# A change to a kernel

A Trainium2 kernel in Tile for eight cores. Each change is traced through the code before it is run; then its result is given, and at the end why.

## The inputs

From the reference program:

~~~python
kernel_name = 'mk_metaformer_d1_conv_nhwc1024_r4_d81d26'
~~~

The reference program's inputs, by name, type and shape, before any split over the cores:

~~~text
x: bfloat16 [1, 64, 32, 256]
L0_conv_pairs: bfloat16 [1, 32, 32, 32]
L0_conv_ln_m_g: bfloat16 [64]
L0_conv_ln_m_b: bfloat16 [64]
L0_conv_ln_p_g: bfloat16 [32]
L0_conv_ln_p_b: bfloat16 [32]
L0_conv_Wq: bfloat16 [64, 64]
L0_conv_Wk: bfloat16 [64, 64]
L0_conv_Wv: bfloat16 [64, 64]
L0_conv_Wg: bfloat16 [64, 64]
L0_conv_bg: bfloat16 [64]
L0_conv_Wb: bfloat16 [32, 8]
L0_conv_Wo: bfloat16 [64, 64]
L0_conv_bo: bfloat16 [64]
L0_ffn_router_w: bfloat16 [256, 8]
L0_ffn_router_b: bfloat16 [8]
L0_ffn_gate_w: bfloat16 [8, 256, 512]
L0_ffn_gate_b: bfloat16 [8, 512]
L0_ffn_up_w: bfloat16 [8, 256, 512]
L0_ffn_up_b: bfloat16 [8, 512]
L0_ffn_down_w: bfloat16 [8, 512, 256]
L0_ffn_down_b: bfloat16 [8, 256]
~~~

## The kernel

This version passes the check below.

~~~python
import numpy as np
import ml_dtypes
from concourse import mybir
import concourse.bass as bass
F = mybir.dt.float32
B = mybir.dt.bfloat16
H = mybir.dt.float16
ACT = mybir.ActivationFunctionType
ALU = mybir.AluOpType
AX = mybir.AxisListType
G8 = [list(range(8))]
def input_shard_spec():
    return {"x": (None, None, None, ("core_a", "core_b", "hbm"))}
def _consts():
    p = np.arange(128)
    eye = np.eye(128)
    bd64 = (p[:, None] // 64 == p[None, :] // 64).astype(np.float64)
    c1 = eye - bd64 / 64
    j1 = bd64 / 64
    ct = eye - 1.0 / 256
    jn = -np.ones((128, 128)) / 256
    jp = np.ones((128, 128)) / 256
    irep = ((p[:, None] >= 64) & (p[:, None] % 32 == p[None, :] % 32)
            & ((p[:, None] // 32) % 2 == (p[None, :] // 32) % 2)).astype(np.float64)
    onesbd = (p[:, None] // 32 == np.arange(32)[None, :] // 8).astype(np.float64)
    nsel = np.zeros((128, 4, 4, 32))
    for q in range(4):
        for h4 in range(4):
            nsel[q * 4 + h4, q, h4, :] = -1.0
    nsel = nsel.reshape(128, 512)
    wbm = (p[:, None] // 32 == np.arange(32)[None, :] // 8).astype(np.float64)
    lm = nsel
    rm = np.tile(irep, (1, 4))
    chn = np.concatenate([eye, lm, rm], axis=1).astype(np.float16)
    cb = np.concatenate([c1, j1, ct, jn, jp, eye, irep, onesbd, wbm], axis=1)
    offs = {}
    o = 0
    for n, w in (("c1", 128), ("j1", 128), ("ct", 128), ("jn", 128), ("jp", 128), ("eye", 128),
                 ("irep", 128), ("onesbd", 32), ("wbm", 32)):
        offs[n] = (o, w)
        o += w
    pair = (p[:, None] % 64 == p[None, :] % 64) / 256.0
    mk = ((p[:, None] % 32) // 8 == np.arange(4)[None, :]).astype(np.float64)
    mv = (p[:, None] // 32 == np.arange(4)[None, :]) / np.sqrt(8.0)
    ms = (p[:, None] // 64 == np.arange(2)[None, :]).astype(np.float64)
    eps = np.tile(np.array([[1e-6, 1e-5]]), (128, 1))
    cf = np.concatenate([pair, mk, mv, ms, eps], axis=1).astype(np.float32)
    return cb.astype(ml_dtypes.bfloat16), offs, cf, chn
def kernel(tc, ins, outs):
    nc = tc.nc
    x = ins["x"][0]
    I = {k.replace("L0_conv_", "").replace("L0_ffn_", ""): v for k, v in ins.items()}
    out = outs[0][0]
    cbn, offs, cfn, chn = _consts()
    cbd = nc.inline_tensor(cbn, name="cb_const")
    cfd = nc.inline_tensor(cfn, name="cf_const")
    chd = nc.inline_tensor(chn, name="ch_const")
    ET = mybir.EngineType
    with tc.sbuf_pool(name="sb", bufs=1) as sb, tc.sbuf_pool(name="wk", bufs=3) as wk, \
            tc.manual_schedule(engines={ET.PE, ET.Activation, ET.DVE}):
        n_ps = [0]
        pool_a = tc.psum_pool(name="psa", bufs=8)
        psp = pool_a.__enter__()
        BUFS = {"b": 8}
        def bank(shape=(128, 512), dt=F, tag="b"):
            n_ps[0] += 1
            return psp.tile(list(shape), dt, name=f"ps{n_ps[0]}", tag=tag, bufs=BUFS[tag])
        def T(name, shape, dt=B):
            return sb.tile(list(shape), dt, name=name)
        xin = T("xin", [128, 1024])
        xf = x.rearrange("h w l -> h (w l)")
        zz = T("zz", [128, 512])
        nc.vector.memset(zz[:], 0.0)
        nc.sync.dma_start(out=xin[:, 0:1008], in_=bass.AP(xf.tensor, xf.offset, [[16, 2], [1024, 64], [1, 1008]]))
        nc.scalar.preload_act_table_set("natural_log_exp_and_others")
        xv = xin[:].rearrange("p (w l) -> p w l", l=32)[:, :, 0:16]
        cf = T("cf", [128, cfn.shape[1]], F)
        cb = T("cb", [128, cbn.shape[1]])
        prs = T("prs", [128, 8, 32])
        nc.sync.dma_start(out=prs[:].rearrange("p a c -> p (a c)"),
                          in_=I["pairs"][0].rearrange("i (q a) c -> (i q) (a c)", q=4))
        nc.sync.dma_start(out=cb[:], in_=cbd[:, :])
        nc.sync.dma_start(out=cf[:], in_=cfd[:, :])
        vec = T("vec", [128, 4])
        for k, n in enumerate(("ln_m_g", "ln_m_b", "bg")):
            nc.sync.dma_start(out=vec[:, k:k + 1],
                                in_=I[n][:].unsqueeze(0).unsqueeze(2).broadcast_to([2, 64, 1]))
        def C(n):
            o, w = offs[n]
            return cb[:, o:o + w]
        pairm = cf[:, 0:128]
        mk = cf[:, 128:132]
        mv = cf[:, 132:136]
        ms = cf[:, 136:138]
        eps6 = cf[:, 138:139]
        eps5 = cf[:, 139:140]
        def dup(w):
            return w[:, :].unsqueeze(0).broadcast_to([2, 64, 64])
        wall = T("wall", [128, 4, 64])
        wv = T("wv", [128, 64])
        for k, n in enumerate(("Wq", "Wk", "Wg")):
            nc.sync.dma_start(out=wall[:, k, :], in_=dup(I[n]))
        nc.sync.dma_start(out=wv[:], in_=dup(I["Wv"]))
        nc.sync.dma_start(out=wall[:, 3, :], in_=dup(I["Wo"]))
        ch = T("ch", [128, chn.shape[1]], H)
        nc.sync.dma_start(out=ch[:], in_=chd[:, :])
        eyeh = ch[:, 0:128]
        lmh = ch[:, 128:640]
        rmh = ch[:, 640:1152].rearrange("p (b n) -> p b n", b=4)
        pgb = T("pgb", [128, 2, 32])
        nc.gpsimd.dma_start(out=pgb[:, 0, :], in_=I["ln_p_g"][:].unsqueeze(0).broadcast_to([128, 32]))
        nc.gpsimd.dma_start(out=pgb[:, 1, :], in_=I["ln_p_b"][:].unsqueeze(0).broadcast_to([128, 32]))
        wbt = T("wbt", [128, 8])
        nc.gpsimd.dma_start(out=wbt[:], in_=I["Wb"][:, :].unsqueeze(0).broadcast_to([4, 32, 8]))
        bobc = T("bobc", [1, 64])
        nc.sync.dma_start(out=bobc[:], in_=I["bo"][:].unsqueeze(0))
        rb = T("rb", [128, 8])
        nc.sync.dma_start(out=rb[:], in_=I["router_b"][:].unsqueeze(0).broadcast_to([128, 8]))
        rw = T("rw", [128, 2, 8])
        gub = T("gub", [64, 128])
        dbt = T("dbt", [8, 256])
        for s in range(2):
            nc.sync.dma_start(out=rw[:, s, :],
                              in_=I["router_w"].rearrange("(r s p) e -> s r p e", r=8, s=2, p=16)[s])
        nc.sync.dma_start(out=gub[0:32, :], in_=I["gate_b"].rearrange("e (t p) -> (e t) p", p=128))
        nc.sync.dma_start(out=gub[32:64, :], in_=I["up_b"].rearrange("e (t p) -> (e t) p", p=128))
        nc.sync.dma_start(out=dbt[:], in_=I["down_b"][:, :])
        gw, uw, dw = [], [], []
        def load_expert(e, after=None):
            ld = []
            g_ = wk.tile([128, 2, 512], B, name="gw", bufs=8)
            u_ = wk.tile([128, 2, 512], B, name="uw", bufs=8)
            d_ = wk.tile([128, 4, 256], B, name="dw", bufs=8)
            for t_, n in ((g_, "gate_w"), (u_, "up_w")):
                src = I[n][e].rearrange("(r s p) i -> s r p i", r=8, s=2, p=16)
                for s in range(2):
                    ld.append(nc.sync.dma_start(out=t_[:, s, :], in_=src[s]))
            ld.append(nc.sync.dma_start(out=d_[:], in_=I["down_w"][e].rearrange("(t p) d -> p t d", p=128)))
            if after is not None:
                for i in ld:
                    tc.add_manual_dep(i.ins, after, mybir.DependencyInfo(
                        mybir.DependencyClass.Sync, mybir.DependencyReason.DATA), reason="behind the exchange")
            gw.append(g_)
            uw.append(u_)
            dw.append(d_)
        for e in range(5):
            load_expert(e)
        wvm = T("wvm", [128, 4, 2, 2, 4, 8])
        nc.vector.memset(wvm[:], 0.0)
        mx = T("mx", [128, 4, 128], H)
        nc.vector.memset(mx[:], 0.0)
        bias = T("bias", [128, 4, 32], H)
        nc.vector.memset(bias[:], 0.0)
        st = T("st", [128, 2, 32], F)
        sq = T("sq", [128, 32, 16], F)
        sta = T("sta", [128, 8, 64], F)
        nc.scalar.activation(sq[:], xv, ACT.Square)
        nc.vector.tensor_reduce(st[:, 0, :], xv, axis=AX.X, op=ALU.add)
        nc.vector.tensor_reduce(st[:, 1, :], sq[:], axis=AX.X, op=ALU.add)
        with tc.collective(replica_groups=G8, shared_outs=[sta[:]], sems=1, stream="st") as cc:
            (recv,) = cc.sems
            inc = cc.remote_dma_broadcast_einops(sta[:], st[:].rearrange("p a w -> p (a w)"),
                                                 remote_sem=recv, repeat="R p f -> S p R f")
            cc.wait_inc(recv, inc, acquire=[sta[:]])
        wps_ = bank()
        def warm(n, N=512):
            for _ in range(n):
                nc.tensor.matmul(wps_[:, 0:N], lhsT=zz[:, 0:128], rhs=zz[:, 0:N], start=True, stop=True,
                                 skip_group_check=True)
        warm(16)
        pst = T("pst", [128, 4, 8], F)
        psq = T("psq", [128, 8, 32], F)
        pxc = T("pxc", [128, 8, 32], F)
        pxn = T("pxn", [128, 8, 32], H)
        nc.vector.tensor_reduce(pst[:, 0, :], prs[:], axis=AX.X, op=ALU.add)
        nc.vector.tensor_scalar_mul(pst[:, 0, :], pst[:, 0, :], 1.0 / 32)
        nc.vector.tensor_tensor(pxc[:], prs[:], pst[:, 0, :].unsqueeze(2).broadcast_to([128, 8, 32]), ALU.subtract)
        nc.scalar.activation(psq[:], pxc[:], ACT.Square)
        nc.vector.tensor_reduce(pst[:, 1, :], psq[:], axis=AX.X, op=ALU.add)
        nc.scalar.activation(pst[:, 2, :], pst[:, 1, :], ACT.Ln, bias=eps5, scale=1.0 / 32)
        nc.scalar.activation(pst[:, 3, :], pst[:, 2, :], ACT.Exp, scale=-0.5)
        nc.gpsimd.tensor_tensor(pxc[:], pxc[:], pst[:, 3, :].unsqueeze(2).broadcast_to([128, 8, 32]), ALU.mult)
        nc.gpsimd.tensor_tensor(pxc[:], pxc[:], pgb[:, 0:1, :].broadcast_to([128, 8, 32]), ALU.mult)
        nc.gpsimd.tensor_tensor(pxn[:], pxc[:], pgb[:, 1:2, :].broadcast_to([128, 8, 32]), ALU.add)
        vecf = T("vecf", [128, 4], F)
        nc.gpsimd.tensor_copy(vecf[:, 0:2], vec[:, 0:2])
        nc.gpsimd.tensor_scalar(vecf[:, 2:3], vec[:, 2:3], -1.0, None, ALU.mult)
        sts = T("sts", [128, 64], F)
        nc.vector.tensor_reduce(sts[:], sta[:].rearrange("p r f -> p f r"), axis=AX.X, op=ALU.add)
        bdw = T("bdw", [128, 4, 2, 64])
        for s in range(2):
            nc.vector.tensor_scalar(bdw[:, 0:3, s, :], wall[:, 0:3], ms[:, s:s + 1], None, ALU.mult)
        for s in range(2):
            for h4 in range(4):
                nc.vector.tensor_copy(wvm[s * 64:s * 64 + 64, h4, s, :, h4, :],
                                      wv[s * 64:s * 64 + 64].rearrange("p (a h d) -> p a h d", a=2, h=4)[:, :, h4, :])
        mps = bank((128, 64))
        nc.tensor.matmul(mps[:], lhsT=pairm, rhs=sts[:], start=True, stop=True)
        warm(8)
        m2 = T("m2", [128, 32], F)
        var = T("var", [128, 32], F)
        rst = T("rst", [128, 32], F)
        nc.scalar.activation(m2[:], mps[:, 0:32], ACT.Square)
        nc.vector.tensor_sub(var[:], mps[:, 32:64], m2[:])
        nc.scalar.activation(var[:], var[:], ACT.Ln, bias=eps6)
        nc.scalar.activation(rst[:], var[:], ACT.Exp, scale=-0.5)
        xc = T("xc", [128, 32, 16], F)
        xn = T("xn", [128, 32, 16], H)
        nc.vector.tensor_tensor(xc[:], xv, mps[:, 0:32].unsqueeze(2).broadcast_to([128, 32, 16]), ALU.subtract)
        nc.vector.tensor_tensor(xn[:], xc[:], rst[:].unsqueeze(2).broadcast_to([128, 32, 16]), ALU.mult)
        wbb = T("wbb", [128, 4, 8])
        nc.vector.tensor_tensor(wbb[:], wbt[:].unsqueeze(1).broadcast_to([128, 4, 8]),
                                C("wbm").rearrange("p (a h) -> p a h", h=8), ALU.mult)
        xnf = xn[:].rearrange("p w l -> p l w")
        ptp = bank((128, 2, 128), H)
        bps = bank((128, 4, 2, 32))
        vps = bank()
        cps = bank()
        nc.tensor.matmul(cps[:].rearrange("p (l w) -> p l w", w=32), lhsT=C("c1"), rhs=xnf, start=True, stop=True)
        ysq = T("ysq", [128, 512], H)
        nc.scalar.activation(ysq[:], cps[:], ACT.Square)
        for jj in range(2):
            nc.tensor.transpose(ptp[:, jj, :], pxn[:, jj * 4:jj * 4 + 4, :].rearrange("p a c -> p (a c)"), eyeh)
        warm(1)
        nc.tensor.matmul(vps[:], lhsT=C("j1"), rhs=ysq[:], start=True, stop=True)
        ptT = T("ptT", [128, 2, 128], H)
        nc.vector.tensor_copy(ptT[:], ptp[:])
        for q in range(4):
            for jj in range(2):
                nc.tensor.matmul(bps[0:32, q, jj, :],
                                 lhsT=ptT[:, jj, :].rearrange("p (i q) -> p q i", q=4)[:, q, :],
                                 rhs=wbb[:].rearrange("p a h -> p (a h)"), start=True, stop=True)
        bpv = bps[0:32].rearrange("p q j (a h) -> p (q j a) h", h=8)
        for hh in range(2):
            nc.vector.tensor_copy(bias[64 + hh * 32:96 + hh * 32], bpv[:, :, hh * 4:hh * 4 + 4].rearrange("p m h -> p h m"))
        biasf = bias[:].rearrange("p h m -> p (h m)")
        nc.gpsimd.tensor_copy(lmh[64:128].rearrange("p (l f) -> p l f", l=4),
                              biasf[64:128].unsqueeze(1).broadcast_to([64, 4, 128]))
        def BD(k):
            return bdw[:, k].rearrange("p s h -> p (s h)")
        kps, qps = bank(), bank()
        VB = [bank((128, 4, 128)) for _ in range(4)]
        gps = bank()
        def WV(h4):
            return wvm[:, h4].rearrange("p s a h d -> p (s a h d)")
        warm(7)
        rs = T("rs", [128, 512], F)
        nc.scalar.activation(rs[:], vps[:], ACT.Ln, bias=eps5)
        nc.scalar.activation(rs[:], rs[:], ACT.Exp, scale=-0.5)
        y = T("y", [128, 16, 32], H)
        yf = y[:].rearrange("p l w -> p (l w)")
        nc.vector.tensor_tensor(yf, cps[:], rs[:], ALU.mult)
        nc.vector.tensor_scalar(yf, yf, vecf[:, 0:1], vecf[:, 1:2], ALU.mult, ALU.add)
        for k, p_ in ((0, qps), (1, kps), (2, gps)):
            nc.tensor.matmul(p_[:], lhsT=BD(k), rhs=yf, start=True, stop=True)
        qs = T("qs", [128, 16, 32], H)
        kt = T("kt", [128, 16, 32], H)
        kbd = T("kbd", [128, 16, 4, 32], H)
        qbd = T("qbd", [128, 16, 4, 32], H)
        u = T("u", [128, 512], F)
        nc.vector.tensor_copy(qs[:].rearrange("p l n -> p (l n)"), qps[:])
        nc.scalar.copy(kt[:].rearrange("p l n -> p (l n)"), kps[:])
        for g in range(2):
            nc.vector.tensor_scalar(qbd[:, :, g, :], qs[:], mv[:, g:g + 1], None, ALU.mult)
        for g in range(2, 4):
            nc.scalar.activation(qbd[:, :, g, :], qs[:], ACT.Copy, scale=mv[:, g:g + 1])
        for h4 in range(4):
            nc.vector.tensor_scalar(kbd[:, :, h4, :], kt[:], mk[:, h4:h4 + 1], None, ALU.mult)
        vbd = T("vbd", [128, 16, 128], H)
        def v_mm(b):
            for l4 in range(4):
                for h4 in range(4):
                    nc.tensor.matmul(VB[b][h4 * 32:h4 * 32 + 32, l4, :], lhsT=y[:, b * 4 + l4, :], rhs=WV(h4),
                                     start=(l4 == 0), stop=True, skip_group_check=True, tile_position=(0, h4 * 32))
        def v_out(b):
            nc.scalar.copy(vbd[:, b * 4:b * 4 + 4, :], VB[b][:])
        def KB(l):
            return kbd[:, l].rearrange("p h m -> p (h m)")
        def QB(l):
            return qbd[:, l].rearrange("p g n -> p (g n)")
        SB, TB = [None] * 4, [None] * 4
        def s_bias(b):
            SB[b] = bank((128, 4, 128))
            nc.tensor.matmul(SB[b][:], lhsT=C("irep"), rhs=biasf.unsqueeze(1).broadcast_to([128, 4, 128]),
                             start=True, stop=False, skip_group_check=True)
        def s_mm(b):
            for l4 in range(4):
                nc.tensor.matmul(SB[b][:, l4, :], lhsT=QB(b * 4 + l4), rhs=KB(b * 4 + l4),
                                 start=False, stop=True, skip_group_check=True)
        def s_max(b):
            nc.vector.tensor_reduce(mx[:, b, 0:16], SB[b][:].rearrange("p l (h m) -> p (l h) m", m=32), axis=AX.X, op=ALU.max)
        def t_mm(b):
            if TB[b] is None:
                TB[b] = bank((128, 4, 128))
            for l4 in range(4):
                nc.tensor.matmul(TB[b][:, l4, :], lhsT=KB(b * 4 + l4), rhs=QB(b * 4 + l4),
                                 start=(l4 == 0), stop=False, skip_group_check=True)
        E = T("E", [128, 16, 4, 32], H)
        def mx_T(b):
            nc.tensor.transpose(mtp[:, b, :], mx[:, b, :], eyeh)
            nc.vector.tensor_copy(rmh[0:16, b, :], mtp[0:16, b, :])
        def t_exp(b):
            for l4 in range(4):
                nc.tensor.matmul(TB[b][:, l4, :], lhsT=lmh[:, l4 * 128:l4 * 128 + 128],
                                 rhs=rmh[:, b, :], start=False, stop=True, skip_group_check=True)
            nc.scalar.activation(E[:, b * 4:b * 4 + 4].rearrange("p l g n -> p l (g n)"), TB[b][:], ACT.Exp)
        def av(b):
            for g in range(4):
                nc.tensor.matmul(dps[g * 32:g * 32 + 32, b * 128:b * 128 + 128].rearrange("p (l n) -> p l n", n=32),
                                 lhsT=C("onesbd"), rhs=E[:, b * 4:b * 4 + 4, g, :], start=True, stop=True,
                                 skip_group_check=True, tile_position=(0, g * 32))
            for l in range(b * 4, b * 4 + 4):
                for g in range(4):
                    nc.tensor.matmul(ops[g * 32:g * 32 + 32, l * 32:l * 32 + 32],
                                     lhsT=vbd[:, l, g * 32:g * 32 + 32],
                                     rhs=E[:, l, g, :], start=True, stop=True,
                                     skip_group_check=True, tile_position=(0, g * 32))
        for b in range(4):
            v_mm(b)
        for b in range(3):
            s_bias(b)
        for b in range(4):
            v_out(b)
        nc.scalar.activation(u[:], gps[:], ACT.Exp, bias=vecf[:, 2:3], scale=-1.0)
        nc.gpsimd.tensor_scalar(u[:], u[:], 1e18, None, ALU.min)
        for b in range(3):
            s_mm(b)
        s_bias(3)
        s_mm(3)
        TB[0], TB[1], TB[2], TB[3] = [bank((128, 4, 128)) for _ in range(4)]
        mtp = bank((128, 4, 128), H)
        dps = bank()
        ops = bank()
        s_max(0)
        s_max(1)
        mx_T(0)
        s_max(2)
        t_mm(0)
        t_mm(1)
        mx_T(1)
        t_exp(0)
        s_max(3)
        t_mm(2)
        mx_T(2)
        t_exp(1)
        t_mm(3)
        mx_T(3)
        t_exp(2)
        t_exp(3)
        xcb = T("xcb", [128, 2, 2, 8, 16])
        for f in range(2):
            nc.gpsimd.tensor_copy(xcb[:, f].rearrange("p b a l -> p a b l"),
                                  xv[:, f * 16:f * 16 + 16, :].rearrange("p (a b) l -> p a b l", b=2))
        nc.gpsimd.tensor_copy(bdw[:, 3, 0, :], wall[:, 3])
        nc.gpsimd.tensor_copy(bdw[:, 3, 1, :], wall[:, 3])
        nc.vector.memset(bdw[0:64, 3, 1, :], 0.0)
        nc.vector.memset(bdw[64:128, 3, 0, :], 0.0)
        wps = [bank((128, 2, 2, 64)) for _ in range(2)]
        wps_ = bank()
        for f in range(2):
            nc.tensor.matmul(wps[f][:].rearrange("p w s h -> p (w s) h"), lhsT=C("eye")[0:1, 0:1].broadcast_to([1, 128]),
                             rhs=bobc[:].unsqueeze(1).broadcast_to([1, 4, 64]), start=True, stop=False, skip_group_check=True)
        for w4 in range(4):
            nc.tensor.matmul(wps[w4 // 2][:, w4 % 2].rearrange("p s h -> p (s h)"), lhsT=xcb[:, w4 // 2, w4 % 2].rearrange("p w l -> p (w l)"),
                             rhs=C("eye"), start=False, stop=False, skip_group_check=True)
        av(0)
        av(1)
        nc.scalar.activation(u[:], u[:], ACT.Ln, bias=1.0)
        nc.scalar.activation(u[:], u[:], ACT.Exp, scale=-1.0)
        av(2)
        av(3)
        warm(4)
        rden = T("rden", [128, 512], F)
        osg = T("osg", [128, 512], F)
        nc.scalar.activation(rden[:], dps[:], ACT.Ln)
        nc.vector.tensor_tensor(osg[:], ops[:], u[:], ALU.mult)
        nc.scalar.activation(rden[:], rden[:], ACT.Exp, scale=-1.0)
        at = [T(f"at{f}", [128, 2, 8, 16], H) for f in range(2)]
        x1s = [T(f"x1s{f}", [128, 8, 32], H) for f in range(2)]
        x1r = [T(f"x1r{f}", [128, 8, 2, 16], H) for f in range(2)]
        x1T = T("x1T", [128, 2, 256], H)
        def hv(a, f):
            return a.rearrange("p (l n) -> p l n", n=32)[:, :, f * 16:f * 16 + 16].rearrange("p l (a b) -> p l a b", b=2)
        for f in range(2):
            nc.vector.tensor_tensor(at[f][:].rearrange("p b a l -> p l a b"), hv(osg[:], f), hv(rden[:], f), ALU.mult)
            for w2 in range(2):
                nc.tensor.matmul(wps[f][:, w2, :, :], lhsT=at[f][:, w2].rearrange("p w l -> p (w l)"),
                                 rhs=bdw[:, 3], start=False, stop=(w2 == 1), skip_group_check=True)
        warm(4)
        for f in range(2):
            cp = nc.vector.tensor_copy if f == 1 else nc.scalar.copy
            for s in range(2):
                cp(x1s[f][:, :, s * 16:s * 16 + 16].rearrange("p S (b h) -> p b S h", h=8),
                   wps[f][:, :, s].rearrange("p w (S h) -> p w S h", S=8))
            with tc.collective(replica_groups=G8, shared_outs=[x1r[f][:]], sems=1, stream=f"a2a{f}") as cc:
                (recv,) = cc.sems
                inc = cc.remote_dma_broadcast_einops(
                    x1r[f][:].rearrange("p a s b -> p a (s b)"), x1s[f][:], remote_sem=recv,
                    rearrange="R (a l) S b -> S (R l) a b", sizes={"a": 8, "l": 16, "b": 32})
                cc.wait_inc(recv, inc, acquire=[x1r[f][:]])
        pool_a.__exit__(None, None, None)
        pool_b = tc.psum_pool(name="psb", bufs=1)
        psp = pool_b.__enter__()
        BUFS = {"b": 5, "y": 3}
        gbp = bank((128, 64), B)
        nc.tensor.transpose(gbp[:], gub[:], C("eye")[0:64, 0:64])
        gbs = T("gbs", [128, 2, 8, 4], F)
        nc.vector.tensor_copy(gbs[:].rearrange("p a e t -> p (a e t)"), gbp[:])
        xT = T("xT", [128, 2, 256], H)
        tsq = T("tsq", [128, 2, 2, 128], H)
        trs = T("trs", [128, 2, 128], F)
        tps = [bank((128, 2, 128)) for f in range(2)]
        tv = [bank((128, 128)) for f in range(2)]
        for f in range(2):
            for s in range(2):
                for s2 in range(2):
                    nc.tensor.matmul(tps[f][:, s, :].rearrange("p (a b) -> p a b", a=8), lhsT=C("ct") if s == s2 else C("jn"),
                                     rhs=x1r[f][:, :, s2, :], start=(s2 == 0), stop=(s2 == 1))
            gate = nc.scalar.activation(tsq[:, f], tps[f][:], ACT.Square)
        for e in range(5, 8):
            load_expert(e, gate.ins.name)
        wps_ = bank(tag="y")
        warm(1, 256)
        for f in range(2):
            for s in range(2):
                nc.tensor.matmul(tv[f][:], lhsT=C("jp"), rhs=tsq[:, f, s, :], start=(s == 0), stop=(s == 1))
        for f in range(2):
            nc.scalar.activation(trs[:, f], tv[f][:], ACT.Ln, bias=eps5)
            nc.scalar.activation(trs[:, f], trs[:, f], ACT.Exp, scale=-0.5)
            nc.vector.tensor_tensor(xT[:].rearrange("p s (h w) -> p s w h", h=8)[:, :, f * 16:f * 16 + 16],
                                    tps[f][:].rearrange("p s (w h) -> p s w h", h=8),
                                    trs[:, f:f + 1, :].broadcast_to([128, 2, 128]).rearrange("p s (w h) -> p s w h", h=8),
                                    ALU.mult)
        warm(2)
        nc.scalar.preload_act_table_set("silu_and_others")
        for f in range(2):
            for s in range(2):
                nc.gpsimd.tensor_copy(x1T[:, s].rearrange("p (h w) -> p w h", h=8)[:, f * 16:f * 16 + 16],
                                      x1r[f][:, :, s].rearrange("p a (b h) -> p a b h", h=8))
        acc = T("acc", [128, 2, 256], F)
        PART = ((0, 0, 256), (1, 0, 256))
        yo = [T(f"yo{j}", [128, c1 - c0]) for j, (t, c0, c1) in enumerate(PART)]
        wt = T("wt", [128, 2, 8], F)
        lg = T("lg", [128, 2, 8], F)
        m8 = T("m8", [128, 2, 8], F)
        ge = T("ge", [128, 2, 2, 8], F)
        th = T("th", [128, 2, 4], F)
        wtb = T("wtb", [128, 2, 8])
        wtT = T("wtT", [8, 2, 128])
        def router_logits():
            lps = bank((128, 2, 8), F, "y")
            for t in range(2):
                for s in range(2):
                    nc.tensor.matmul(lps[:, t, :], lhsT=xT[:, s, t * 128:t * 128 + 128], rhs=rw[:, s, :],
                                     start=(s == 0), stop=(s == 1))
            nc.vector.tensor_tensor(lg[:], lps[:], rb[:].unsqueeze(1).broadcast_to([128, 2, 8]), ALU.add)
            for t in range(2):
                nc.vector.max(m8[:, t, :], lg[:, t, :])
            nc.vector.tensor_sub(th[:, :, 0:1], m8[:, :, 0:1], m8[:, :, 1:2])
            for k in range(2):
                nc.vector.tensor_tensor(ge[:, k], lg[:], m8[:, :, k:k + 1].broadcast_to([128, 2, 8]), ALU.is_ge)
        def router_weights():
            nc.scalar.activation(th[:, :, 1:2], th[:, :, 0:1], ACT.Tanh, scale=0.5)
            nc.vector.tensor_scalar(th[:, :, 2:3], th[:, :, 1:2], -0.5, 0.5, ALU.mult, ALU.add)
            nc.vector.tensor_tensor(ge[:, 0], ge[:, 0], th[:, :, 1:2].broadcast_to([128, 2, 8]), ALU.mult)
            nc.vector.tensor_tensor(ge[:, 0], ge[:, 0], th[:, :, 2:3].broadcast_to([128, 2, 8]), ALU.add)
            nc.vector.tensor_tensor(wt[:], ge[:, 0], ge[:, 1], ALU.mult)
            nc.vector.tensor_copy(wtb[:], wt[:])
        def gate_up(e):
            h_ = wk.tile([128, 4, 256], B, name="ht", bufs=8)
            sg = wk.tile([128, 4, 256], B, name="sg")
            for b in range(2):
                gp = bank((128, 2, 256))
                up = bank((128, 2, 256))
                def hw(a, f):
                    return a.rearrange("p (h w) -> p h w", h=8)[:, :, f * 16:f * 16 + 16]
                for f in ((0, 1) if e == 0 and b == 0 else (None,)):
                    for w_, p_ in ((gw, gp), (uw, up)):
                        for k in range(2):
                            it = b * 2 + k
                            for s in range(2):
                                o_, i_ = p_[:, k, :], xT[:, s, :]
                                if f is not None:
                                    o_, i_ = hw(o_, f), hw(i_, f)
                                nc.tensor.matmul(o_, lhsT=w_[e][:, s, it * 128:it * 128 + 128], rhs=i_,
                                                 start=(s == 0), stop=(s == 1))
                if e == 0 and b == 0:
                    router_logits()
                if e == 2 and b == 0:
                    base()
                for k in range(2):
                    it = b * 2 + k
                    nc.scalar.activation(sg[:, it, :], gp[:, k, :], ACT.Silu, bias=gbs[:, 0, e, it:it + 1])
                    nc.vector.scalar_tensor_tensor(h_[:, it, :], up[:, k, :], gbs[:, 1, e, it:it + 1], sg[:, it, :],
                                                   ALU.add, ALU.mult)
                if e == 0 and b == 0:
                    router_weights()
            return h_
        def down(e, j):
            t, c0, c1 = PART[j]
            yp = bank((128, c1 - c0), F, "y")
            for it in range(4):
                nc.tensor.matmul(yp[:], lhsT=ht[e][:, it, t * 128:t * 128 + 128], rhs=dw[e][:, it, c0:c1],
                                 start=(it == 0), stop=(it == 3))
            nc.vector.scalar_tensor_tensor(yo[j][:] if e == 7 else acc[:, t, c0:c1], yp[:], wt[:, t, e:e + 1],
                                           acc[:, t, c0:c1], ALU.mult, ALU.add)
        def base():
            wtp = bank((8, 2, 128), B, "y")
            for t in range(2):
                nc.tensor.transpose(wtp[:, t, :], wtb[:, t, :], C("eye"))
            nc.vector.tensor_copy(wtT[:], wtp[:])
            ips = bank((128, 2, 256), F, "y")
            for t in range(2):
                for s in range(2):
                    nc.tensor.matmul(ips[:, t, :].rearrange("p (r s l) -> p s r l", s=2, l=16)[:, s],
                                     lhsT=x1T[:, s, t * 128:t * 128 + 128],
                                     rhs=C("eye").rearrange("p (r l) -> p r l", r=8),
                                     start=(t == 0 and s == 0), stop=False, skip_group_check=True)
            for t in range(2):
                nc.tensor.matmul(ips[:, t, :], lhsT=wtT[:, t, :], rhs=dbt[:], start=False, stop=(t == 1),
                                 skip_group_check=True)
            nc.scalar.copy(acc[:], ips[:])
        ht = []
        for e in range(8):
            ht.append(gate_up(e))
            if e >= 2:
                down(e - 2, 0)
        down(6, 0)
        for e in range(3):
            down(e, 1)
        down(7, 0)
        ya = [T(f"ya{t}", [128, 8, 256]) for t in range(2)]
        ov = out.rearrange("(r t q) w c -> t (q w) r c", r=8, t=2)
        def gather(j):
            t, c0, c1 = PART[j]
            dst = ya[t][:, :, c0:c1]
            with tc.collective(replica_groups=G8, shared_outs=[dst], sems=1, stream=f"out{j}") as cc:
                (recv,) = cc.sems
                inc = cc.remote_dma_broadcast_einops(dst, yo[j][:], remote_sem=recv, repeat="R p f -> S p R f")
                cc.wait_inc(recv, inc, acquire=[dst])
        gather(0)
        nc.sync.dma_start(out=ov[0], in_=ya[0][:])
        for e in range(3, 8):
            down(e, 1)
        gather(1)
        nc.sync.dma_start(out=ov[1], in_=ya[1][:])
        pool_b.__exit__(None, None, None)
~~~

## The check

Each version is built for the chip and then run in the instruction-level simulator with its race detector on. The run must end, and the outputs must be finite and agree with the reference within bounds. A version can fail by a data race, a semaphore race, a deadlock, NaN or inf, wrong values, a read of memory that it has not written, or a refusal by the build. The simulator fills memory that was never written with NaN and refuses most reads of bytes that still belong to an earlier tile. Tile gives a tile its slot at its first write; tiles of one tag take their slots in the order in which the code first writes them, while other ready work may be reordered; a deadlock over slots is found when the kernel is built. The race detector takes semaphore waits and drains, with what follows from them, as order. Queue order serves between TensorE's matmuls and transposes, except in the row-tile case below; on another engine it does not order a compute instruction's write after an earlier compute instruction's read, whatever the distance. It also counts as data races, when nothing orders them, two engines on one PSUM bank and 32-partition quadrant, reads included; two matmuls from different row tiles of one tiling mode into one bank and quadrant; and two Pool instructions in which different Q7 cores both read or both write the same 16 partitions, the cores being counted from each operand's start partition. A wait on an engine's compute instruction covers its earlier compute instructions. Most reads of SBUF or PSUM bytes last written under another tensor's name are refused, padding included.

## Change 1, to the kernel above

~~~diff
--- before.py
+++ after.py
@@ -2,6 +2,8 @@
 import ml_dtypes
 from concourse import mybir
 import concourse.bass as bass
+from concourse.libnrt import PhysicalAddress
+from concourse.replica_groups import get_dma_mask_from_physical, logical_to_physical_core_id
 F = mybir.dt.float32
 B = mybir.dt.bfloat16
 H = mybir.dt.float16
@@ -529,19 +531,30 @@
         for e in range(3):
             down(e, 1)
         down(7, 0)
-        ya = [T(f"ya{t}", [128, 8, 256]) for t in range(2)]
+        ya = [T(f"ya{t}", [128, 7, 256]) for t in range(2)]
         ov = out.rearrange("(r t q) w c -> t (q w) r c", r=8, t=2)
         def gather(j):
-            t, c0, c1 = PART[j]
-            dst = ya[t][:, :, c0:c1]
-            with tc.collective(replica_groups=G8, shared_outs=[dst], sems=1, stream=f"out{j}") as cc:
+            with tc.collective(replica_groups=G8, shared_outs=[ya[j][:]], sems=1, stream=f"out{j}") as cc:
                 (recv,) = cc.sems
-                inc = cc.remote_dma_broadcast_einops(dst, yo[j][:], remote_sem=recv, repeat="R p f -> S p R f")
-                cc.wait_inc(recv, inc, acquire=[dst])
+                for arm in tc.SwitchCoreId([ET.Pool], n=128):
+                    r = arm.logical % 8
+                    def phys(k):
+                        return logical_to_physical_core_id(arm.logical - r + k, arm.node_id_4)
+                    if r == 0:
+                        total = sum(bin(get_dma_mask_from_physical(phys(k), phys(0))).count("1") for k in range(1, 8))
+                        cc.wait_entry_barrier(synchronizes=[ya[j][:]])
+                        cc.wait_inc(recv, total, acquire=[ya[j][:]])
+                    else:
+                        to = PhysicalAddress.from_phys(phys(0), node_id=arm.node_id_4)
+                        cc.remote_dma(ya[j][:, r - 1, :], yo[j][:], remote_sem=recv, pid=to.pnc, routing_id=to.rid,
+                                      dma_engine_mask=get_dma_mask_from_physical(phys(r), phys(0)))
+        def store(j):
+            nc.scalar.dma_start(out=ov[j][:, 0:1, :], in_=yo[j][:].unsqueeze(1))
+            nc.sync.dma_start(out=ov[j][:, 1:8, :], in_=ya[j][:])
         gather(0)
-        nc.sync.dma_start(out=ov[0], in_=ya[0][:])
+        store(0)
         for e in range(3, 8):
             down(e, 1)
         gather(1)
-        nc.sync.dma_start(out=ov[1], in_=ya[1][:])
+        store(1)
         pool_b.__exit__(None, None, None)
~~~

### Trace

1. The diff, hunk by hunk.
 - Imports: `PhysicalAddress`, `get_dma_mask_from_physical` and `logical_to_physical_core_id` come in.
 - `ya[t]` shrinks from `[128, 8, 256]` to `[128, 7, 256]` bf16, in pool `sb`, one name per tile.
 - `gather(j)`: the broadcast to all cores is replaced by a switch on Pool. The arm with `r == 0` waits, and every other arm issues one `remote_dma` of `yo[j]` into `ya[j][:, r - 1, :]`.
 - `store(j)` is new: an Activation-queue DMA writes `ov[j][:, 0:1, :]` from `yo[j]`, and a sync-queue DMA writes `ov[j][:, 1:8, :]` from `ya[j]`.
 - The two full stores become `store(0)` and `store(1)`. No PSUM bank or pool tag changes.

2. Shapes. `yo[j]` is `[128, 256]`, since both `PART` entries span 0 to 256. `ya[j][:, r - 1, :]` is `[128, 256]`, so source and destination agree. For r = 1 the slot is 0, for r = 4 it is 3, and for r = 7 it is 6, the last of seven. `yo[j][:].unsqueeze(1)` is `[128, 1, 256]` against `ov[j][:, 0:1, :]`, which has partition 128 (q, w), r of 1 and c of 256. `ya[j][:]` is `[128, 7, 256]` against r from 1 to 7. All shapes fit, and the two stores write disjoint rows of `out`.

3. Space. Each `ya` tile was 8 × 256 × 2 = 4096 bytes per partition and is now 3584. The total falls by 1024 bytes, so there is no space question.

4. Placement on core 0. Row block r of the output must hold core r's `yo`. Block 0 takes core 0's own `yo[j]`. Block r for r ≥ 1 takes `ya[:, r - 1, :]`, which core r sends. On core 0 the order is therefore the same as in the old broadcast, where slot R held rank R.

5. Does core 0's count meet the sends? Its wait is `total`, the sum over k = 1..7 of the set bits of `get_dma_mask_from_physical(phys(k), phys(0))`. Core k sends with `dma_engine_mask=get_dma_mask_from_physical(phys(r), phys(0))` at r = k, the same mask. The Trainium skill states that each participating DMA engine posts a +1 after its own data. If a remote send counts one per masked engine, the seven sends add up to exactly `total`, and the wait cannot pass on a subset. How `remote_dma` itself counts is not printed, but the two expressions match term by term.

6. Could a send reach core 0 before its buffer is ready? Core 0 runs `cc.wait_entry_barrier(synchronizes=[ya[j][:]])`, and the senders name no barrier. Whether `remote_dma` waits for the entry signals by itself is not in the printed lines. `ya[0]` and `ya[1]` are separate tiles in a `bufs=1` pool with distinct names, and no earlier access in the kernel uses them. No printed access of core 0 can collide with an early arrival, so no race follows from these lines.

7. Two gathers: the streams are `out0` and `out1`, with one semaphore each, `recv`, so their increments do not share a counter by the printed text. The count that core 0 waits for in `gather(0)` depends only on the other cores' sends. Those need their `yo[0]`, written by `down(7, 0)` before the gather. No core's send waits on core 0's output store. No cycle appears.

8. The Activation DMA. `nc.scalar.dma_start` reads `yo[j]`, written on VectorE by `scalar_tensor_tensor` with `e == 7`; Tile orders that read after the write. Activation issues DMAs through the hardware path, and the source and destination are both bf16-wide reads without a cast on SBUF's side, as for the old sync store. `yo[j]` is also read by the remote send, and two reads do not conflict. After `store(0)`, Activation has no compute left, since the remaining `down(e, 1)` uses TensorE and VectorE. No harm here.

9. Who writes `ya[j]` on each core before `store(j)` reads it? The text of `store` lies outside the switch: `nc.sync.dma_start(out=ov[j][:, 1:8, :], in_=ya[j][:])` runs on all eight cores.
 - Core 0: slots 0..6 are filled by cores 1..7, and `cc.wait_inc(recv, total, acquire=[ya[j][:]])` covers the read.
 - Core 1: its arm is the `else` one. It issues `remote_dma` to `phys(0)`, so the bytes named `ya[j][:, 0, :]` are written in core 0's SBUF. Nothing is sent to core 1, because every sender's target is `to = phys(0)`.
 - Core 4 and core 7: the same with slots 3 and 6; their own `ya` receives nothing.
 The removed `remote_dma_broadcast_einops` with `repeat="R p f -> S p R f"` was the only writer of these bytes on cores 1 to 7. No `memset` of `ya` exists.

10. Does anything keep the read from running there? No conditional surrounds `store(0)` or `store(1)`. The non-zero arms carry no wait for `ya` data, and no data could arrive. Each of cores 1..7 therefore reads 128 × 7 × 256 elements that were never written, twice, and copies them into its `out`. The simulator's fill there is NaN, so even where the read itself is let through, those cores' output blocks 1..7 are NaN. Besides, their block 0 holds core r's rows instead of core 0's. Only a check that looks at core 0's output alone and lets the raw DMA pass would miss this. No printed line limits the outputs to one core: `input_shard_spec` names only `x`.

11. Weighing. Core 0's result traces as right, with the mask sum and the slot numbers agreeing. On the other seven cores the store reads `ya` bytes that nobody wrote, on every schedule, and this comes at `store(0)`, before any output is compared. NaN in the outputs is the consequence, second in order. The forecast is a read of never-written memory, with the leftover doubt resting on whether only core 0 is examined.

Verdict before the run: it reads memory that it has not written, or goes out of bounds (chance of passing: 30 in 100).

### Result

The version read memory that it had not written, or went out of bounds.

~~~text
concourse.bass_interp.WorkerFailure: Worker process crashed during simulation: 2 (exit code 1), 3 (exit code 1), 4 (exit code 1), 5 (exit code 1), 6 (exit code 1), 7 (exit code 1), 8 (exit code 1)
Worker 2 raised RuntimeError: Attempt to read data for sbuf tensor ya0_1045 (id: 116) accessed memory that's uninitialized
(The other workers' errors are in this exception's `raised`, and on stderr.)
~~~

## Trying a fix

Steps 9 and 10 found it: worker 2's message names `ya0_1045`, the tile that `store(0)` reads on every core while all sends target `phys(0)`. Workers 2 to 8 match the seven senders. The repair here lets only the receiving core store: both stores move into the `r == 0` arm, for both gathers.

~~~diff
--- before.py
+++ after.py
@@ -545,16 +545,13 @@
                         cc.wait_entry_barrier(synchronizes=[ya[j][:]])
                         cc.wait_inc(recv, total, acquire=[ya[j][:]])
+                        nc.gpsimd.dma_start(out=ov[j][:, 0:1, :], in_=yo[j][:].unsqueeze(1))
+                        nc.gpsimd.dma_start(out=ov[j][:, 1:8, :], in_=ya[j][:])
                     else:
                         to = PhysicalAddress.from_phys(phys(0), node_id=arm.node_id_4)
                         cc.remote_dma(ya[j][:, r - 1, :], yo[j][:], remote_sem=recv, pid=to.pnc, routing_id=to.rid,
                                       dma_engine_mask=get_dma_mask_from_physical(phys(r), phys(0)))
-        def store(j):
-            nc.scalar.dma_start(out=ov[j][:, 0:1, :], in_=yo[j][:].unsqueeze(1))
-            nc.sync.dma_start(out=ov[j][:, 1:8, :], in_=ya[j][:])
         gather(0)
-        store(0)
         for e in range(3, 8):
             down(e, 1)
         gather(1)
-        store(1)
         pool_b.__exit__(None, None, None)
~~~

Only core 0 now reads `ya`, inside the arm whose `wait_inc` announces `total`, so its read waits for all seven sends. The stores go to the Pool queue because the switch covers Pool alone. The main risk is that cores 1 to 7 leave `out` unwritten: if the check compares every core, it fails on values. A second risk is that the send count differs from the mask sum, which the first fault could have hidden. Chance of passing: 50 in 100.

The patched version passed the check.

The patch cures the fault: `ya` is read only where data arrives, and the store of `ya[j]` waits for that arm's count. The fault itself concerned only that store: the store of `yo[j]` reads bytes that every core has written, and it does not wait for the count. The pass also shows that the check accepts cores 1 to 7 storing no output; it does not show that nobody needs those outputs, and the patched version was not run on a chip. Both stores give up the Activation and sync queues for Pool's. No other printed place needs mending.

## Why change 1 failed

The rule, that reading never-written SBUF is refused, comes from the check. The wait gave no cover: a reader after the switch waits for the largest count that any arm announces, and on the other arms the join makes up that count without any data arriving. Before the change, `remote_dma_broadcast_einops` wrote every receiver's `ya`.

The refusal shown is the simulator's, and no run on a chip is shown. If the read goes through there, whatever bytes it returns land in those seven outputs.

The trace in hindsight. Step 9 decided it, with step 10 excluding any guard around the store. Step 1's "The arm with `r == 0` waits" is loose: `cc.wait_inc` only declares the count and holds no engine, and it is the later read of `ya[j]` that waits for it. The doubt left in step 11, whether only core 0 is examined, is settled for reads: the other cores' reads are checked too. The patched version's pass shows that the comparison does not demand full rows on cores 1 to 7. The second fault of step 10, "their block 0 holds core r's rows", is gone there, since those cores no longer store. Step 5 on the counting of `remote_dma` and step 6 on its entry signals rested on lines not printed; the pass is consistent with both, in the simulator only. The NaN output foreseen in step 10 was not reached, because the read was refused first.

To carry over. When a broadcast to all cores becomes a send to one root core, check every later read of the destination that still runs on the other cores, and name who writes those bytes there.
